# A change to a kernel

A Trainium2 kernel in Tile. Each change is traced through the code before it is run; then its result is given, and at the end why.

## The inputs

From the reference program:

~~~python
kernel_name = 'mk_seq_postln_d4_jaxref_r8_78e143'
~~~

The reference program's inputs, by name, type and shape:

~~~text
L0_attn_x: float32 [1, 1024, 256]
L0_attn_Wq: float32 [256, 2048]
L0_attn_Wk: float32 [256, 512]
L0_attn_Wv: float32 [256, 512]
L0_attn_Wo: float32 [2048, 256]
L0_attn_lam: float32 [16]
L0_ffn_Wr: float32 [256, 8]
L0_ffn_Wg: float32 [8, 256, 256]
L0_ffn_Wu: float32 [8, 256, 256]
L0_ffn_Wd: float32 [8, 256, 256]
L1_attn_Wq: float32 [256, 2048]
L1_attn_bq: float32 [2048]
L1_attn_Wk: float32 [256, 2048]
L1_attn_bk: float32 [2048]
L1_attn_Wv: float32 [256, 2048]
L1_attn_bv: float32 [2048]
L1_attn_Wo: float32 [2048, 256]
L1_attn_bo: float32 [256]
L1_ffn_w_gate_up: float32 [2048, 256]
L1_ffn_w_proj: float32 [256, 1024]
L2_attn_W_qkv: float32 [768, 256]
L2_attn_W_proj: float32 [256, 256]
L2_ffn_gate_W_packed: int32 [2048, 128]
L2_ffn_gate_scales: float32 [2048, 8]
L2_ffn_up_W_packed: int32 [2048, 128]
L2_ffn_up_scales: float32 [2048, 8]
L2_ffn_down_W_packed: int32 [256, 1024]
L2_ffn_down_scales: float32 [256, 64]
L3_attn_Wq: float32 [2048, 256]
L3_attn_Wk: float32 [512, 256]
L3_attn_Wv: float32 [512, 256]
L3_attn_Wo: float32 [256, 2048]
L3_attn_q_scale: float32 [128]
L3_attn_k_scale: float32 [128]
L3_ffn_router_w: float32 [64, 256]
L3_ffn_gate_up_proj: float32 [64, 128, 256]
L3_ffn_down_proj: float32 [64, 256, 64]
L3_ffn_shared_gate_w: float32 [64, 256]
L3_ffn_shared_up_w: float32 [64, 256]
L3_ffn_shared_down_w: float32 [256, 64]
L3_ffn_shared_expert_gate_w: float32 [1, 256]
~~~

## The kernel

This version passes the check below. Parts that the changes do not touch are left out, as marked.

~~~python
import math
from contextlib import ExitStack, contextmanager
import ml_dtypes
import numpy as np
import concourse.bass as bass
import concourse.tile as tile
from concourse import mybir
from concourse._compat import with_exitstack
from concourse.masks import make_causal_mask, make_identity
F32 = mybir.dt.float32
F32R = mybir.dt.float32r
BF16 = mybir.dt.bfloat16
# ... lines 13 to 17 left out
P = 128
T = 1024
NT = T // P
D = 256
NC = D // P
HALF = 512
# ... lines 24 to 26 left out
class Kit:
# ... lines 28 to 66 left out
    def bank(self):
        return self.tile("bank", [P, HALF])
# ... lines 69 to 76 left out
    def constants(self):
# ... lines 78 to 84 left out
        self.short_ident, self.short_causal = (
            const(n, [P, P], BF16) for n in ("short_ident", "short_causal")
        )
        nc.gpsimd.tensor_copy(self.short_ident, self.ident)
        nc.gpsimd.tensor_copy(self.short_causal, self.causal)
        self.ones = const("ones", [P, 1])
        nc.gpsimd.memset(self.ones, 1.0)
        self.blocks = const("blocks", [P, P], BF16)
        nc.gpsimd.memset(self.blocks, 0.0)
        for h in (0, 64):
            nc.gpsimd.memset(self.blocks[h : h + 64, h : h + 64], 1.0)
        iota = const("iota_i", [P, 8], I32)
        nc.gpsimd.iota(iota, pattern=[[1, 8]], base=0, channel_multiplier=0)
        self.iota8 = const("iota", [P, 8])
        nc.gpsimd.tensor_copy(self.iota8, iota)
        self.minus_half = const("minus_half", [P, 1])
        nc.gpsimd.memset(self.minus_half, -0.5)
        self.eps = {}
        for e in (LN_EPS, float(np.finfo(np.float32).eps), 1e-6, 128e-6):
            self.eps[e] = const(f"eps{len(self.eps)}", [P, 1])
            nc.gpsimd.memset(self.eps[e], e)
        self.x = self.tile("state", [P, NT, D], tag="x")
        self.xT = self.tile("state", [P, NC, PAD + T], tag="xT")
        nc.gpsimd.memset(self.xT[:, :, :PAD], 0.0)
    def catch_up(self):
        while self.later:
            self.later.pop(0)()
    def in_order(self, transfers=False):
        e = mybir.EngineType
        engines = {e.PE, e.Activation, e.DVE, e.Pool}
        return self.tc.manual_schedule(engines=engines | {e.SP} if transfers else engines)
    def xcols(self, c, lo, n):
        return self.xT[:, c, PAD + lo : PAD + lo + n]
    def project(self, out, weight, lo, n):
        for c in range(NC):
            self.nc.tensor.matmul(
                out, lhsT=weight(c), rhs=self.xcols(c, lo, n), start=c == 0, stop=c == NC - 1
            )
    def project_rows(self, out, weight, lo, n=P):
        for c in range(NC):
            self.nc.tensor.matmul(
                out, lhsT=self.xcols(c, lo, n), rhs=weight(c), start=c == 0, stop=c == NC - 1
            )
    def transpose_two(self, t, split=False, parts=None):
        ps = self.bank()
        for c in range(NC):
            for i in range(2):
                at = (c * 2 + i) * P
                cols = slice(c, D, 2) if split else slice(c * P, (c + 1) * P)
                self.nc.tensor.transpose(
                    ps[:, at : at + P], self.x[:, t + i, cols], self.ident
                )
        ps = ps.rearrange("p (c n) -> p c n", c=NC)
# ... lines 138 to 145 left out
        for half in range(2):
            self.norm_half(half)
    def norm_half(self, half):
        tiles = range(4 * half, 4 * half + 4)
# ... lines 150 to 163 left out
    def power(self, v, n, eps, scale=1.0, tag=None):
        r = self.tile("st", [P, n], tag=tag, bufs=tag and 4)
        self.nc.vector.tensor_scalar(r, v, scale, eps, ALU.mult, ALU.add)
        self.nc.gpsimd.tensor_tensor(r, r, self.minus_half.to_broadcast([P, n]), ALU.pow)
        return r
# ... lines 169 to 178 left out
    def add_rows(self, t, y):
        self.nc.vector.tensor_tensor(self.x[:, t, :], y, self.x[:, t, :], ALU.add)
    def exp_scores(self, scores, n, scale=None, masked=False):
        nc = self.nc
        if not masked:
            nc.vector.tensor_tensor(
                scores[:, n - P : n], scores[:, n - P : n], self.causal, ALU.add
            )
        st = self.tile("st", [P, 3])
        top, total, low = (st[:, i : i + 1] for i in range(3))
# ... lines 189 to 193 left out
        nc.scalar.activation(
            probs[:, :n], scores[:, :n], AF.Exp, bias=top,
            scale=1.0 if scale is None else scale, accum_out=total,
        )
        return probs, total
    def norm_probs(self, probs, n, total):
        self.nc.vector.reciprocal(total, total)
        self.nc.gpsimd.tensor_scalar(probs[:, :n], probs[:, :n], total, 1.0, ALU.mult, ALU.mult)
    def scores(self, query, key, n, masked=False):
# ... lines 203 to 209 left out
        if masked:
            self.nc.tensor.matmul(
                s[:, n - P : n], lhsT=self.short_ident, rhs=self.short_causal, start=False,
# ... lines 213 to 215 left out
    LAG = 3
    def ffn(self, chunks, count, hidden, before=iter(()), lag=LAG):
        nc = self.nc
        acc = [self.wide() for _ in range(NC)]
        held = {}
        def add_up(i, half):
            size, gate, up, down, more = held[i] if half == 0 else held.pop(i)
            if up is None:
                both = self.bank()
                self.project(both, gate, half * HALF, HALF)
                g, u = both[:size], both[size:]
            else:
                g, u = self.bank()[:size], self.bank()[:size]
                self.project(g, gate, half * HALF, HALF)
                next(before, None)
                self.project(u, up, half * HALF, HALF)
                next(before, None)
            h = hidden(g, u, half, more)
            for m in range(NC):
                nc.tensor.matmul(
                    acc[m][:, half * HALF : (half + 1) * HALF],
                    lhsT=down[:, m * P : (m + 1) * P], rhs=h, start=i == 0, stop=i == count - 1,
                )
        for i in range(count + lag):
            if i < count:
                held[i] = next(chunks)
                add_up(i, 0)
# ... lines 243 to 252 stand in the diff
        yT = [self.tile("p4", [P, HALF]) for _ in range(NC)]
        cols = slice(half * HALF, (half + 1) * HALF)
        for m in range(NC):
            (nc.scalar.copy if m else nc.vector.tensor_copy)(yT[m], acc[m][:, cols])
        for t in range(4 * half, 4 * half + 4):
            ps = self.bank()[:, :D]
            for m in range(NC):
                nc.tensor.transpose(
                    ps[:, m * P : (m + 1) * P], yT[m][:, t % 4 * P : (t % 4 + 1) * P], self.ident
                )
            if scale is None:
                self.add_rows(t, ps)
            else:
                nc.vector.scalar_tensor_tensor(
                    self.x[:, t, :], ps, scale[:, t % 4 : t % 4 + 1], self.x[:, t, :],
                    ALU.mult, ALU.add,
# ... lines 269 to 322 left out
class Pipe:
    LAG = 5
# ... lines 325 to 330 left out
    def then(self, steps):
        self.queued.append([self.LAG, steps])
    def unit(self, query, key, blocks, pair, slot, scale=None, masked=False):
        k = self.k
        before = self.norm()
# ... lines 336 to 340 left out
    def norm(self):
        while self.turning:
            self.left -= self.turn_on()
        before, self.first = self.first, None
# ... lines 345 to 355 left out
        for waiting in self.soon, self.queued:
# ... lines 357 to 383 left out
    def drain(self):
        while self.first or self.queued or self.rest or self.soon:
            self.turn(self.norm())
# ... lines 387 to 390 left out
def window_masks(k):
# ... lines 392 to 395 left out
        rows = slice(h * 64, h * 64 + 64)
# ... lines 397 to 409 left out
    k.same = k.tile("mask", [P, P], BF16, tag="same")
    for h in (0, 64):
        rows = slice(h, h + 64)
        nc.gpsimd.tensor_copy(
            k.same[rows].rearrange("p (a n) -> p a n", a=2),
            k.ident[rows, rows].unsqueeze(1).to_broadcast([64, 2, 64]),
        )
def attn0(k, a):
# ... lines 418 to 435 left out
    for pair in range(2):
        nc.sync.dma_start(
            out=lam[pair * 64 : pair * 64 + 64],
            in_=a["L0_attn_lam"].rearrange("(g p r) -> g p r", g=4, p=2)[:, pair, :]
            .unsqueeze(0).to_broadcast([64, 4, 2]),
# ... lines 441 to 443 left out
    def rotated(weight, half, first, second, scale):
        parts = []
        for i in range(2):
# ... lines 447 to 449 left out
            twice = ps.unsqueeze(1).to_broadcast([P, 2, HALF])
            by = table[:, :, half * HALF : (half + 1) * HALF]
            if scale == 1.0:
                nc.vector.tensor_tensor(t, twice, by, ALU.mult)
            else:
                nc.vector.scalar_tensor_tensor(t, twice, scale, by, ALU.mult, ALU.mult)
# ... lines 456 to 459 left out
        for rows, out in first:
            nc.gpsimd.tensor_tensor(out, x[rows, 0], y[rows, 1], ALU.subtract)
        for rows, out in second:
            nc.gpsimd.tensor_tensor(out, y[rows, 0], x[rows, 1], ALU.add)
        yield
    keys, queries = {}, {}
    def operands(g, half):
        heads = range(g, g + 2) if g % 2 == 0 else ()
        if half == 0:
            for j in heads:
# ... lines 470 to 472 left out
        if heads:
# ... lines 474 to 491 left out
        for pair in range(2):
# ... lines 493 to 496 left out
    odd, even = [], []
    wr = k.tile("const", [P, NC, 8], tag="wr")
    nc.sync.dma_start(out=wr, in_=a["L0_ffn_Wr"].rearrange("(c p) e -> p c e", p=P))
    k.moe_rows = k.tile("dram", [T, D], tag="moe_rows")
    k.chosen = k.tile("const", [P, 2, NT], tag="chosen")
    k.prob = k.tile("const", [P, 2, NT], tag="prob")
    def close(t):
        stats = k.tile("st", [P, 4, 2], tag="stats", bufs=2)
        for i in range(2):
            k.add_stats(t + i, stats)
        rstd = k.power(stats[:, t % 4 : t % 4 + 2, 1], 2, LN_EPS, tag="root")
        yield
        for i in range(2):
            k.norm_tile(t + i, stats, rstd[:, i : i + 1])
        nc.sync.dma_start(
            out=k.moe_rows[t * P : (t + 2) * P, :].rearrange("(t p) d -> p t d", p=P),
            in_=k.x[:, t : t + 2, :],
        )
        yield
        k.transpose_two(t)
        yield
        ps = k.bank()[:, :16].rearrange("p (t e) -> p t e", t=2)
        for i in range(2):
            k.project_rows(ps[:, i, :], lambda c: wr[:, c, :], (t + i) * P)
        logits, top = (k.tile("st", [P, 2, 8]) for _ in range(2))
        which = k.tile("st", [P, 2, 8], U32)
        nc.vector.tensor_copy(logits, ps)
        for i in range(2):
            nc.vector.max(top[:, i, :], logits[:, i, :])
            nc.vector.max_index(which[:, i, :], top[:, i, :], logits[:, i, :])
        for i in range(2):
            nc.vector.tensor_copy(k.chosen[:, i, t : t + 2], which[:, :, i])
        nc.vector.tensor_tensor(
            k.prob[:, 1, t : t + 2], top[:, :, 1], top[:, :, 0], ALU.subtract
        )
        yield
    closing = []
    def close_on():
        if closing and next(closing[0], k) is k:
            closing.pop(0)
    def make_values(t):
        vt = k.tile("v", [P, 512])
        ps = k.bank()
# ... lines 540 to 550 left out
    with k.in_order(transfers=True):
        for _ in operands(*runs[0]):
            pass
        units = [(g, t) for g in range(4) for t in range(NT)]
        ahead, made, outputs = iter(()), {}, {}
        for i in range(len(units) + 5):
            if i - 3 in made:
                made[i - 3] = attn0_turned(k, made[i - 3])
            if i < len(units):
                g, t = units[i]
                if t % 4 == 0:
                    for _ in ahead:
                        pass
                    at = i // 4 + 1
                    ahead = operands(*runs[at]) if at < len(runs) else iter(())
# ... lines 566 to 568 left out
                if g == 0:
                    make_values(t)
# ... lines 571 to 577 left out
            if i - 4 in made:
                g, t = units[i - 4]
# ... lines 580 to 586 left out
            if i >= 5 and units[i - 5][0] == 3 and units[i - 5][1] % 2:
                closing.append(close(units[i - 5][1] - 1))
        while closing:
            close_on()
def attn0_probs(k, t, g, queries, keys, lam):
    nc = k.nc
    sc = k.wide()
    for r in range(2):
        rows = slice(r * 64, r * 64 + 64)
        mask = k.near_first if t == 0 else k.near
        nc.tensor.matmul(
            sc[:, r * HALF : (r + 1) * HALF].rearrange("p (f b n) -> p f b n", f=2, b=2),
            lhsT=k.same[rows], rhs=mask[rows].unsqueeze(1).to_broadcast([64, 2, 2, P]),
# ... lines 600 to 613 left out
    top, total = st[:, 0, :], st[:, 1, :]
# ... lines 615 to 618 left out
    for r in range(2):
        for f in range(2):
            for b in range(2):
                at = r * 4 + f * 2 + b
                nc.scalar.activation(
                    e[:, r, f, b, :], sc[:, r, f, b, :], AF.Exp, bias=top[:, at : at + 1],
                    accum_out=total[:, at : at + 1],
                )
    yield
    by = total.rearrange("p (r f b) -> p r f b", r=2, f=2)
    factor, sums, norm = (st[:, 2 + i, :4].rearrange("p (r b) -> p r b", r=2) for i in range(3))
    nc.vector.reciprocal(factor, by[:, :, 1, :])
    nc.vector.tensor_tensor(factor, factor, by[:, :, 0, :], ALU.mult)
    nc.vector.tensor_tensor(
        factor, factor, lam[:, g, :].unsqueeze(2).to_broadcast([P, 2, 2]), ALU.mult
    )
    diff = k.tile("diff", [P, 2, 2, P])
    for r in range(2):
        for b in range(2):
            nc.vector.scalar_tensor_tensor(
                diff[:, r, b, :], e[:, r, 1, b, :], factor[:, r, b : b + 1], e[:, r, 0, b, :],
                ALU.mult, ALU.add,
# ... lines 641 to 645 left out
    nc.vector.scalar_tensor_tensor(norm, by[:, :, 0, :], 1e-6, sums, ALU.mult, ALU.add)
    norm = st[:, 4, :4]
    nc.vector.reciprocal(norm, norm)
    four = diff.rearrange("p r b n -> p (r b) n")
    nc.gpsimd.tensor_tensor(four, four, norm.unsqueeze(2).to_broadcast([P, 4, P]), ALU.mult)
    yield four
def attn0_turned(k, four):
# ... lines 653 to 658 left out
    for at in range(4):
        k.nc.sync.dma_start(
            out=pt[:, at].rearrange("p r b q -> p (r b q)"), in_=turned[at * 32 : at * 32 + 32]
# ... lines 662 to 672 left out
    oT = k.tile("ot", [P, 4, 2, 64])
# ... lines 674 to 691 left out
def ffn0(k, a):
# ... lines 693 to 696 left out
    rows = k.moe_rows
# ... lines 698 to 709 left out
    before, all_ones = (k.tile("route", [P, P], BF16, tag=n, bufs=1) for n in ("before", "ones"))
# ... lines 711 to 713 left out
        channel_multiplier=-1,
    )
    count = k.tile("route", [P, P], I32, tag="count", bufs=1)
    nc.gpsimd.iota(count, pattern=[[1, P]], base=0, channel_multiplier=0)
    cols = k.tile("route", [P, P], tag="cols", bufs=1)
    nc.gpsimd.tensor_copy(cols, count)
    part = k.tile("route", [P, 1], I32, tag="part", bufs=1)
    nc.gpsimd.iota(part, pattern=[[1, 1]], base=0, channel_multiplier=1)
    place = k.tile("route", [P, 1], tag="place", bufs=1)
    nc.gpsimd.tensor_copy(place, part)
    mine = k.tile("route", [P, 2, NT, 8], tag="mine", bufs=1)
    nc.vector.tensor_tensor(
        mine, cols[:, :8].unsqueeze(1).unsqueeze(1).to_broadcast([P, 2, NT, 8]),
        k.chosen.unsqueeze(3).to_broadcast([P, 2, NT, 8]), ALU.is_equal,
    )
    taken = small([P, NT + 1, 8], BF16)
    nc.vector.memset(taken[:, NT, :], 0.0)
    nc.vector.tensor_tensor(taken[:, :NT, :], mine[:, 0], mine[:, 1], ALU.add)
    rank = k.bank()[:, : (NT + 1) * 8].rearrange("p (t e) -> p t e", e=8)
    nc.tensor.matmul(
        rank, lhsT=before, rhs=taken, start=True, stop=False, skip_group_check=True
    )
    for t in range(NT):
        nc.tensor.matmul(
            rank[:, t + 1 :, :], lhsT=all_ones,
            rhs=taken[:, t, :].unsqueeze(1).to_broadcast([P, NT - t, 8]),
            start=False, stop=t == NT - 1, skip_group_check=True,
        )
    number = small([P, 8], I32)
    nc.vector.tensor_scalar(number, rank[:, NT, :], 127.0, None, ALU.add)
    nc.vector.tensor_scalar(number, number, 7, None, ALU.logical_shift_right)
    sums = [small([P, 16]) for _ in range(4)]
    for t in sums:
        nc.vector.memset(t[:, :8], 0.0)
    nc.vector.tensor_copy(sums[0][:, 8:], number)
    for i, by in enumerate((1, 2, 4)):
        nc.vector.tensor_tensor(
            sums[i + 1][:, 8:], sums[i][:, 8:], sums[i][:, 8 - by : 16 - by], ALU.add
        )
    ends, starts = sums[3][:, 8:], sums[3][:, 7:15]
    at = k.tile("route", [P, NT, 8], tag="at", bufs=1)
    nc.vector.scalar_tensor_tensor(
        at, starts.unsqueeze(1).to_broadcast([P, NT, 8]), float(P), rank[:, :NT, :],
        ALU.mult, ALU.add,
    )
    nc.vector.tensor_tensor(
        mine, mine, at.unsqueeze(1).to_broadcast([P, 2, NT, 8]), ALU.mult
    )
    slot = small([P, 2 * NT])
    nc.vector.tensor_reduce(slot, mine.rearrange("p k t e -> p (k t) e"), axis=AX.X, op=ALU.add)
    slots = k.tile("const", [P, 2 * NT], I32, tag="slots")
    nc.vector.tensor_copy(slots, slot)
    column, block = small([P, 2 * NT], I32), small([P, 2 * NT], I32)
    nc.vector.tensor_scalar(column, slots, 127, None, ALU.bitwise_and)
    nc.vector.tensor_scalar(block, slots, 7, None, ALU.logical_shift_right)
    is_column = k.tile("route", [P, 2 * NT, P], BF16, tag="is_column", bufs=1)
    is_block = k.tile("route", [P, 2, NT, 2, blocks], BF16, tag="is_block", bufs=1)
    hit = k.tile("route", [P, 2, NT, blocks], tag="hit", bufs=1)
    nc.vector.tensor_tensor(
        hit.rearrange("p k t b -> p (k t) b"),
        cols[:, :blocks].unsqueeze(1).to_broadcast([P, 2 * NT, blocks]),
        block.unsqueeze(2).to_broadcast([P, 2 * NT, blocks]), ALU.is_equal,
    )
    nc.vector.tensor_scalar(is_block[:, :, :, 0, :], hit, place, None, ALU.mult)
    for i in range(2):
        nc.vector.tensor_tensor(
            is_block[:, i, :, 1, :], hit[:, i],
            cols[:, :NT].unsqueeze(2).to_broadcast([P, NT, blocks]), ALU.mult,
        )
    ps = k.bank()[:, : 2 * blocks].rearrange("p (i b) -> p i b", i=2)
    for i in range(2 * NT):
        if i % 4 == 0:
            nc.vector.tensor_tensor(
                is_column[:, i : i + 4, :], cols.unsqueeze(1).to_broadcast([P, 4, P]),
                column[:, i : i + 4].unsqueeze(2).to_broadcast([P, 4, P]), ALU.is_equal,
            )
        nc.tensor.matmul(
            ps, lhsT=is_column[:, i, :], rhs=is_block[:, i // NT, i % NT],
            start=i == 0, stop=i == 2 * NT - 1,
        )
    passed = k.tile("route", [P, blocks, 7], tag="passed", bufs=1)
    nc.vector.tensor_tensor(
        passed, ends[:, :7].unsqueeze(1).to_broadcast([P, blocks, 7]),
        cols[:, :blocks].unsqueeze(2).to_broadcast([P, blocks, 7]), ALU.is_le,
    )
    expert = small([P, blocks])
    nc.vector.tensor_reduce(expert, passed, axis=AX.X, op=ALU.add)
    experts = k.tile("route", [P, blocks], I32, tag="experts", bufs=1)
# ... lines 802 to 805 left out
    nc.vector.scalar_tensor_tensor(tokens, ps[:, 1, :], float(P), low, ALU.mult, ALU.add)
# ... lines 807 to 809 left out
    nc.vector.tensor_scalar(p1, p2, 1.0, None, ALU.add)
# ... lines 811 to 814 left out
        taken_rows[b] = k.tile("rows", [P, D])
        k.gather(taken_rows[b], rows, tokens[:, b : b + 1])
    def two_transposes(x):
        ps = k.bank()[:, :D]
# ... lines 819 to 826 left out
        ps, x = k.bank(), xTs.pop(b)
# ... lines 828 to 833 left out
        nc.scalar.activation(s, ps[:, :D], AF.Silu)
        nc.vector.scalar_tensor_tensor(h, s, 7.0, ps[:, D:], ALU.min, ALU.mult)
        hs[b] = e, h
    def turned_hidden(b):
        e, h = hs.pop(b)
        hTs[b] = e, k.tile("hT", [P, NC, P])
        nc.scalar.copy(hTs[b][1], two_transposes(h))
    def down(b):
        e, h = hTs.pop(b)
        ps = k.bank()[:, :D]
        for c in range(NC):
            nc.tensor.matmul(
                ps, lhsT=h[:, c, :], rhs=wd[:, bass.ds(e, 1), c, :],
                start=c == 0, stop=c == NC - 1,
            )
        y = k.tile("y", [P, D])
        nc.scalar.copy(y, ps)
        nc.sync.dma_start(out=results[b * P : (b + 1) * P, :], in_=y)
    with k.in_order():
        turned(0)
        for b in range(blocks + 2):
            if b + 1 < blocks:
                turned(b + 1)
            if b < blocks:
                hidden(b)
            if 0 <= b - 1 < blocks:
                turned_hidden(b - 1)
            if 0 <= b - 2 < blocks:
                down(b - 2)
            tile_, late = divmod(b - 1, 2)
            if 0 <= tile_ < len(ternary_tiles):
                next(ternary_tiles[tile_], None)
                if not late and tile_ + 2 < len(ternary_tiles):
                    next(ternary_tiles[tile_ + 2])
    k.moe = results, slots, prob
def attn1(k, a):
    nc = k.nc
    k.pt_bufs, k.turned = {7: 2, 15: 2}, 15 * P
# ... lines 872 to 897 left out
    for _ in load(0):
        pass
    bo = k.tile("bv", [P, D], tag="bo", bufs=1)
    nc.sync.dma_start(out=bo, in_=a["L1_attn_bo"].unsqueeze(0).to_broadcast([P, D]))
# ... lines 902 to 904 left out
        ps = k.bank()[:, :256]
        k.project(ps, lambda c: wq[j // 4][:, c, (j % 4) * P : (j % 4 + 1) * P], g * 256, 256)
        out = queries[g].rearrange("p h (t j) -> p h t j", j=16)[:, :, :, j]
        ps = ps.rearrange("p (h t) -> p h t", h=4)
        nc.scalar.activation(out, ps, AF.Identity, bias=scaled_bq[:, j : j + 1], scale=scale)
    def make_keys(g, h, half):
        if half == 0:
            keys[g, h] = k.tile("k", [P, T])
        ps, at = k.bank(), 4 * g + h
        k.project(ps, lambda c: ws[g][0][:, c, h * P : (h + 1) * P], half * HALF, HALF)
        nc.scalar.activation(
            keys[g, h][:, half * HALF : (half + 1) * HALF], ps, AF.Identity,
            bias=bk[:, at : at + 1],
        )
    def make_values(g, t):
        vt = values[g, t] = k.tile("v", [P, 512])
        ps = k.bank()
        k.project_rows(ps, lambda c: ws[g][1][:, c, :], t * P)
        nc.scalar.copy(vt, ps)
    pieces = []
    for g in range(4):
        pieces += [(make_queries, g, j) for j in range(16)]
        pieces += [(make_keys, g, 0, 0)]
        pieces += [(make_values, g, t) for t in range(3)]
        pieces += [(make_keys, g, *at) for at in ((0, 1), (1, 0), (1, 1))]
        pieces += [(make_values, g, t) for t in range(3, 8)]
        pieces += [(make_keys, g, h, half) for h in (2, 3) for half in range(2)]
    done = set()
    def project_next():
        piece = pieces.pop(0)
        piece[0](*piece[1:])
        done.add(piece)
        return 512 * COLUMN if piece[0] is make_queries else 1024 * COLUMN
    def before_values(g, t):
        return 16 * g if t >= 3 else 16 * (g - 1)
    def ensure(*piece):
        while piece not in done:
            kind, g = pieces[0][:2]
            if kind is make_values:
                pipe.reach(before_values(*pieces[0][1:]))
            pipe.left -= project_next()
    def more():
        if not pieces or pieces[0][1] > now[0] + 1:
            return None
        kind, g, i = pieces[0][:3]
        if kind is not make_queries and len(ws.get(g, ())) < 3:
            return None
        if kind is make_keys and 4 * g + i > 4 * now[0] + now[1] + 4:
            return None
# ... lines 954 to 960 stand in the diff
            y = k.bank()[:, :D]
            for h in range(4):
                nc.tensor.matmul(
                    y, lhsT=outs[g, h, half][:, s * P : (s + 1) * P], rhs=ws[g][2][:, h, :],
                    start=h == 0, stop=h == 3,
                )
            k.add_rows(4 * half + s, y)
            if g == 0:
                k.add_rows(4 * half + s, bo)
            yield 4 * D * COLUMN
    def attend(g, h, half, pair, units):
        count = 4 * half + 2 * pair + 2
        ensure(make_values, g, count - 1)
        out = k.bank()[:, : 2 * P]
        for b in range(count):
            last = b == count - 1
# ... lines 977 to 983 stand in the diff
            outs[g, h, half][:, pair * 2 * P : (pair + 1) * 2 * P], out, AF.Identity,
# ... lines 985 to 991 stand in the diff
    gathered = []
    closing = {}
    def add_results(t):
        closing[t] = k.tile("st", [P, 4, 2], tag="stats", bufs=2)
        for j in (t, t + 1):
            for i in range(2):
                nc.vector.scalar_tensor_tensor(
                    k.x[:, j, :], gathered.pop(0), prob[:, i, j : j + 1], k.x[:, j, :],
                    ALU.mult, ALU.add,
                )
            k.add_stats(j, closing[t])
    def take_root(t):
        at = t % 4
        closing[t] = closing[t], k.rsqrt(closing[t][:, at : at + 2, 1], 2, LN_EPS)
    def close(t):
        for i in range(2):
            k.norm_tile(t + i, closing[t][0], closing[t][1][:, i : i + 1])
        k.transpose_two(t)
    beside, now = ffn2_weights(k, a), [0, 0]
    pipe = Pipe(k, 1.85, 0.36, more)
    with k.in_order(transfers=True):
        for t in range(NT):
            two = k.tile("ot", [P, 2, D])
            for i in range(2):
                gathered.append(two[:, i, :])
                k.gather(gathered[-1], results, slots[:, i * NT + t : i * NT + t + 1])
        for t, count in ((0, 0), (2, 3), (4, 4), (6, 5)):
            add_results(t)
            for i in range(count - 1):
                project_next()
            take_root(t)
            if count:
                project_next()
            close(t)
        for count, (g, h, half, s) in enumerate(units):
# ... lines 1027 to 1037 stand in the diff
            if s % 2 == 0:
                pipe.reach(count // 2 - 3)
                pair = Pair(k, (blocks, blocks + 1), on_pe=(g, h) == (3, 3))
            pipe.unit(
                queries[g][:, h, (blocks - 1) * P : blocks * P],
                lambda lo, n: keys[g, h][:, lo : lo + n], blocks, pair, s % 2,
                masked=g == 3,
            )
            if s % 2:
                pipe.then(attend(g, h, half, s // 2, pair))
            pipe.fill()
            for _ in range(2 if count % 4 == 3 else 1):
                next(beside, None)
        for _ in pipe.drain():
            pass
        for _ in beside:
            k.catch_up()
        k.catch_up()
def ternary(k, source, shape, out):
    nc = k.nc
    raw = k.tile("prep", shape, tag="raw", bufs=2)
    nc.sync.dma_start(out=raw, in_=source)
    raw = raw if len(shape) == 2 else raw.rearrange("p a b -> p (a b)")
# ... lines 1061 to 1064 left out
    nc.scalar.activation(size, raw, AF.Abs)
    nc.scalar.activation(sign, raw, AF.Sign)
    yield
    ps = k.bank()
    nc.tensor.matmul(ps, lhsT=k.blocks, rhs=size, start=True, stop=True)
# ... lines 1070 to 1073 left out
    nc.vector.tensor_tensor(size, size, mean, ALU.add)
# ... lines 1075 to 1078 left out
def ffn1_weights(k, a):
    k.ternary = []
    for j in range(2):
        for n in ("gate", "up", "down"):
            k.ternary.append(k.tile("dram", [P, 2, HALF], BF16, tag=f"ternary_{n}{j}"))
            for i in range(2):
                out = k.ternary[-1][:, i, :]
                if n == "down":
                    at = (4 * j + 2 * i) * P
                    rows = a["L1_ffn_w_proj"][at : at + 2 * P, :]
                    rows = rows.rearrange("(n p) h -> p n h", p=P)
                    yield ternary(k, rows, [P, 2, D], out)
                else:
                    at = (j + (2 if n == "up" else 0)) * 512
                    rows = a["L1_ffn_w_gate_up"][i * P : (i + 1) * P, at : at + 512]
                    yield ternary(k, rows, [P, 512], out)
def ffn1(k, a):
    nc = k.nc
    tiles = [k.reload(t, F32R) for t in k.ternary]
    xs = [k.tile("parts", [P, NC, T], F32R) for _ in range(2)]
    for t in range(0, NT, 2):
# ... lines 1100 to 1109 left out
    def add_up(i, half):
        gate, up, down = tiles[i // 4 * 3 : i // 4 * 3 + 3]
        cols = slice(i % 4 * P, (i % 4 + 1) * P)
        down = down.rearrange("p a (b h) -> p (a b) h", b=2)[:, i % 4, :]
        g, u = k.bank(), k.bank()
        project(g, gate[:, :, cols], half * HALF)
        project(u, up[:, :, cols], half * HALF)
        s, h, square = (k.tile("t2", [P, HALF]) for _ in range(3))
        nc.scalar.activation(s, g, AF.Silu)
        nc.vector.tensor_tensor(h, s, u, ALU.mult)
        parts = [k.tile("t2", [P, HALF], F32R) for _ in range(2)]
        k.split2(h, *parts)
        total = squares[:, half * HALF : (half + 1) * HALF]
        if i == 0:
            nc.gpsimd.tensor_tensor(total, h, h, ALU.mult)
        else:
            nc.scalar.activation(square, h, AF.Square)
            nc.gpsimd.tensor_tensor(total, total, square, ALU.add)
        for m in range(NC):
            for n, part in enumerate(parts):
                nc.tensor.matmul(
                    acc[m][:, half * HALF : (half + 1) * HALF],
                    lhsT=down[:, m * P : (m + 1) * P], rhs=part,
                    start=i == n == 0, stop=i == 7 and n == 1,
                )
    def finish(half):
        ps = k.bank()[:, :4]
        for i in range(4):
            at = (4 * half + i) * P
            nc.tensor.matmul(
                ps[:, i : i + 1], lhsT=squares[:, at : at + P], rhs=k.ones, start=True, stop=True
            )
        norm = k.rsqrt(ps, 4, float(np.finfo(np.float32).eps), 1.0 / 1024)
        k.add_ffn(acc, half, norm)
# ... lines 1144 to 1153 stand in the diff
    wq, wk, wv = (
        k.weights([P, NC, D], a[n].rearrange("(c p) f -> p c f", p=P))
        for n in ("L2_attn_Wq", "L2_attn_Wk", "L2_attn_Wv")
    )
    wo = k.weights([P, 4, D], a["L2_attn_W_proj"].rearrange("(h p) m -> p h m", p=P))
    odd, sides = (k.tile("const", [P, 1], tag=n) for n in ("odd", "sides"))
    nc.vector.tensor_reduce(odd, k.ident[:, 1::2], axis=AX.X, op=ALU.add)
    nc.vector.tensor_scalar(sides, odd, -2.0, 1.0, ALU.mult, ALU.add)
    ones = []
    for pair in range(2):
        mark = k.tile("st", [P, 1])
        nc.vector.tensor_reduce(
            mark, k.ident.rearrange("p (h i) -> p h i", h=2)[:, :, 2 * pair : 2 * pair + 2],
            axis=AX.XY, op=ALU.add,
        )
        ones.append(k.tile("tops", [P, P], F32R, tag=f"ones{pair}", bufs=1))
        nc.vector.tensor_copy(ones[-1], mark.to_broadcast([P, P]))
# ... lines 1171 to 1181 left out
    nc.gpsimd.tensor_copy(
        pick.rearrange("p (j i) -> p j i", i=32),
        k.ident[:, 16::32].unsqueeze(2).to_broadcast([P, 4, 32]),
# ... lines 1185 to 1192 left out
    found, ready = {}, set()
    projected, parts, placed, whole = {}, {}, {}, set()
    def project(*what):
        n, c, half = what
# ... lines 1197 to 1205 left out
    def split_low(*what):
# ... lines 1207 to 1211 left out
        whole.add(what)
    def place(n, ch, half):
        assert (n, ch // 2, half) in whole
        (t, shift), (c, i) = rows_of[n], divmod(ch, 2)
        ps = placed[n, ch, half] = k.wide().rearrange("p (i n) -> p i n", i=2)
        for pair in range(2):
            for part in range(2):
                at = 2 + (2 * i + pair) * P - part * shift
                nc.tensor.matmul(
                    ps[:, pair, :], lhsT=t[:, at : at + P], rhs=parts[n, c, half][part],
                    start=part == 0, stop=part == 1,
                )
    def take(copy, n, ch, half):
# ... lines 1225 to 1228 left out
        if n:
            ready.add((ch, half))
# ... lines 1231 to 1251 left out
        for _ in range(3):
            yield
        load_rows(*loads.pop(0))
    def load_rows(n, c, frm):
        for i in range(2):
# ... lines 1257 to 1260 left out
            if n:
                ready.add((2 * c + i, 1))
# ... lines 1263 to 1276 left out
    def rows(j, n=32):
        return slice(n * j, n * j + n)
    def maxima(ch, half, top):
        assert (ch, half) in ready
# ... lines 1281 to 1309 left out
        for pair in range(2):
            nc.vector.tensor_copy(both[:, :, :, 2 * pair + 1], both[:, :, :, 2 * pair])
        ps = k.wide()[:, :HALF]
# ... lines 1313 to 1316 left out
        nc.scalar.activation(high, ps, AF.Copy, scale=sides)
        nc.vector.scalar_tensor_tensor(tall, ps, odd, high.bitcast(F32), ALU.mult, ALU.add)
# ... lines 1319 to 1327 left out
        before = None
# ... lines 1329 to 1360 left out
    def finish(ch, half, out, outs):
        sums = k.tile("ot", [P, HALF])
# ... lines 1363 to 1369 left out
        for _ in range(4):
# ... lines 1371 to 1377 left out
        for _ in range(4):
            yield
        ps = k.wide()[:, :HALF]
        nc.tensor.matmul(ps, lhsT=pick, rhs=sums, start=True, stop=True)
        nc.vector.tensor_tensor(sums, sums, ps, ALU.mult)
        outs.append(sums)
# ... lines 1384 to 1387 left out
        for s in range(4):
            project_out(half, s, outs)
            yield
            k.add_stats(4 * half + s, stats)
        rstd = k.power(stats[:, :, 1], 4, LN_EPS)
        for _ in range(2):
# ... lines 1394 to 1401 left out
    def project_out(half, s, outs):
        y = k.bank()[:, :D]
        for i in range(4):
            nc.tensor.matmul(
                y, lhsT=outs[i][:, s * P : (s + 1) * P], rhs=wo[:, i, :],
# ... lines 1407 to 1409 left out
    def finish_last(out, outs):
        sums, inv = k.tile("ot", [P, HALF]), k.tile("ot", [P, HALF])
        outs.append(sums)
        nc.scalar.copy(sums, out)
        ps = k.bank()
        nc.tensor.matmul(ps, lhsT=pick, rhs=sums, start=True, stop=True)
        for s in range(4):
# ... lines 1417 to 1419 left out
            project_out(1, s, outs)
# ... lines 1421 to 1424 left out
    with k.in_order():
        units = [(ch, half) for half in range(2) for ch in range(4)]
        ahead = in_turn(*(maxima(*u, tops[i % 2]) for i, u in enumerate(units)))
# ... lines 1428 to 1444 left out
        for _ in range(2):
# ... lines 1446 to 1464 left out
        for _ in range(3):
            next(placing)
            next(ahead)
        outs, ending = {0: [], 1: []}, iter(())
        for ch, half in units:
# ... lines 1470 to 1483 left out
            if (ch, half) != units[-1]:
                ending = finish(ch, half, out, outs[half])
                next(ending)
        finish_last(out, outs[1])
def ffn2_weights(k, a):
# ... lines 1489 to 1503 left out
    def load_scales(j, n):
        scales = k.tile("prep", [P, HALF], tag="scales", bufs=1)
        if n != "down":
            rows = a[f"L2_ffn_{n}_scales"][:, j * 512 : (j + 1) * 512]
            nc.gpsimd.dma_start(out=scales, in_=rows.unsqueeze(1).to_broadcast([8, 16, 512]))
        for i in range(2 if n == "down" else 0):
            rows = a["L2_ffn_down_scales"][(2 * j + i) * 8 : (2 * j + i + 1) * 8, :]
            nc.gpsimd.dma_start(
                out=scales[:, i * D : (i + 1) * D],
                in_=rows.unsqueeze(1).to_broadcast([8, 16, D]),
# ... lines 1514 to 1519 left out
    for at, (j, n) in enumerate(work):
        after = work[at + 1] if at + 1 < len(work) else None
# ... lines 1522 to 1549 left out
def ffn2(k, a):
# ... lines 1551 to 1553 left out
    def chunks():
        for j in range(4):
            gate, up, down = (k.reload(t) for t in k.dequantized[3 * j : 3 * j + 3])
            down = down.rearrange("p i (n h) -> p i n h", n=2)
            for n in range(2):
                for i in range(2):
                    units = slice(n * 256 + i, (n + 1) * 256, 2)
                    yield (
                        P, lambda c, w=gate, s=units: w[:, c, s],
                        lambda c, w=up, s=units: w[:, c, s], down[:, i, n, :], None,
                    )
    def hidden(g, u, half, more):
        t, h = (k.tile("t2", [P, HALF]) for _ in range(2))
        nc.scalar.activation(t, g, AF.Square)
        nc.vector.tensor_scalar(t, t, 0.044715, 1.0, ALU.mult, ALU.add)
        nc.vector.tensor_tensor(t, g, t, ALU.mult)
        nc.scalar.activation(t, t, AF.Tanh, scale=0.7978845608028654)
        nc.vector.scalar_tensor_tensor(h, t, 1.0, g, ALU.add, ALU.mult)
# ... lines 1572 to 1574 left out
def attn3(k, a):
# ... lines 1576 to 1595 left out
    for _ in load(0):
# ... lines 1597 to 1604 left out
    def close(t):
        at = t % 4
        rstd = k.power(stats[t // 4][:, at : at + 2, 1], 2, LN_EPS, tag="root")
# ... lines 1608 to 1614 left out
        ps = k.bank()[:, :130].rearrange("p (t e) -> p t e", t=2)
# ... lines 1616 to 1618 left out
        low, total, inv, gate = (st[:, i, :] for i in range(4))
# ... lines 1620 to 1622 left out
        nc.vector.tensor_tensor(probs, logits, low.unsqueeze(2).to_broadcast(shape), ALU.add)
# ... lines 1624 to 1626 left out
        nc.vector.tensor_reduce(total, probs, axis=AX.X, op=ALU.add)
        nc.vector.reciprocal(inv, total)
        nc.vector.tensor_tensor(probs, probs, inv.unsqueeze(2).to_broadcast(shape), ALU.mult)
# ... lines 1630 to 1635 left out
        nc.vector.tensor_reduce(total, probs, axis=AX.X, op=ALU.add)
        nc.vector.reciprocal(inv, total)
        comb = k.tile("t2", [P, 2, 65])
        nc.vector.tensor_tensor(
            comb[:, :, :64], probs, inv.unsqueeze(2).to_broadcast(shape), ALU.mult
        )
        nc.vector.tensor_scalar(gate, gate, 1.0, None, ALU.add)
# ... lines 1643 to 1645 left out
        ps = k.bank()[:65, : 2 * P]
# ... lines 1647 to 1652 left out
        if k.closing and next(k.closing[0], k) is k:
            k.closing.pop(0)
    ones = k.tile("const", [P, 32], tag="ones32")
    nc.gpsimd.memset(ones, 1.0)
    raw, total, keys, values, queries, factors = {}, {}, {}, {}, {}, {}
    def make_rows(t):
        half = t // 4
        if t % 4 == 0:
            raw[half], total[half] = k.tile("raw", [P, 4, 512]), k.tile("st", [P, 16])
        ps = k.bank()
        k.project_rows(ps, lambda c: wk[:, c, :], t * P)
        rows = raw[half][:, t % 4, :]
        nc.scalar.copy(rows, ps)
        waste = k.tile("t2", [P, P], tag="waste", bufs=1)
        for h in range(4):
            nc.scalar.activation(
# ... lines 1669 to 1679 stand in the diff
            keys[h] = k.tile("k", [P, T])
        ps = k.bank()
        for t in range(4):
            nc.tensor.transpose(
                ps[:, t * P : (t + 1) * P], raw[half][:, t, h * P : (h + 1) * P], k.ident
            )
        nc.scalar.activation(
            keys[h][:, half * HALF : (half + 1) * HALF], ps, AF.Copy, scale=ks
        )
    def make_values(t):
        vt = values[t] = k.tile("v", [P, 512])
        ps = k.bank()
        k.project_rows(ps, lambda c: wv[:, c, :], t * P)
        nc.scalar.copy(vt, ps)
    squares = {}
    def make_queries(g, half, h):
        qt = queries[g, half, h] = k.tile("q", [P, HALF])
        ps = k.bank()
        k.project(ps, lambda c: ws[g][0][:, c, h * P : (h + 1) * P], half * HALF, HALF)
        nc.scalar.activation(qt, ps, AF.Copy, scale=qs)
        squares[h] = k.tile("t2", [P, HALF])
        nc.scalar.activation(squares[h], ps, AF.Square)
    added = {}
    def make_sums(g, half):
        ps = k.bank()
        for h in range(4):
            nc.tensor.matmul(
                ps[32 * h : 32 * h + 32], lhsT=ones, rhs=squares[h], start=True, stop=True
            )
        added[g, half] = k.tile("t2", [P, HALF], tag="sums", bufs=1)
        nc.scalar.copy(added[g, half], ps)
    def make_factors(g, half):
        sums, ps = added.pop((g, half)), k.bank()
        for s in range(4):
            nc.tensor.transpose(
# ... lines 1715 to 1729 stand in the diff
    pieces += [(make_factors, 0, 1)]
    for g in range(1, 4):
        for half in range(2):
            pieces += [(make_queries, g, half, h) for h in range(4)]
            pieces += [(make_sums, g, half), (make_factors, g, half)]
    measures = {make_keys: 0.5, norm_rows: 0.1, make_sums: 2.0, make_factors: 0.5}
    done = set()
    def project_next():
        piece = pieces.pop(0)
        piece[0](*piece[1:])
        done.add(piece)
        return measures.get(piece[0], 1024 * COLUMN)
    def ensure(*piece):
        while piece not in done:
            pipe.left -= project_next()
    def more():
        if not pieces or pieces[0][1:] in summed:
            return None
        if pieces[0][0] is make_sums:
            summed.append(pieces[0][1:])
        if pieces[0][0] in (make_queries, make_sums, make_factors):
            late = 2 * pieces[0][1] + pieces[0][2] > 2 * now[0] + now[1] // 4 + 2
            if late or pieces[0][1] not in ws:
                return None
        return project_next()
    outs = {}
    def attend(g, b, pair, units):
        ensure(make_values, b)
        out = k.bank()[:, : 2 * P]
        for i in range(b + 1):
            units.values(out, values[i][:, g * P : (g + 1) * P], i, i == b)
            if i % 4 == 3 and i < b:
                yield 8 * P * COLUMN
        if pair == 0:
            outs[g, b] = k.tile("ot", [P, HALF])
        oT = outs[g, b]
        nc.scalar.copy(oT[:, pair * 2 * P : (pair + 1) * 2 * P], out)
        pipe.pairs += 1
        if pair:
            pipe.soon.append([2, add_up(g, b, oT)])
        yield (b % 4 + 1) * 2 * P * COLUMN
    def add_up(g, b, oT):
        project_heads(k, b, oT, ws[g][1])
        if g == 3:
            if b % 4 == 0:
                stats[b // 4] = k.tile("st", [P, 4, 2], tag="stats", bufs=2)
            k.add_stats(b, stats[b // 4])
            if b % 2:
                k.closing.append(close(b - 1))
        yield 4 * D * COLUMN
    now, summed = [0, 0], []
    pipe = Pipe(k, 1.5, 0.36, more)
    with k.in_order(transfers=True):
        for g in range(4):
            for b in range(NT):
# ... lines 1785 to 1805 left out
        for _ in pipe.drain():
            close_on()
def ffn3(k, a):
    nc = k.nc
    def chunks():
        gu = wd = None
        for p in range(32):
# ... lines 1813 to 1816 left out
                        "(c p) f -> p c f", p=P
                    ),
                )
            if p % 4 == 0:
                wd = k.weights([P, 4, D], a["L3_ffn_down"][:, p * D : (p + 4) * D])
            at = (p % 2) * 256
            yield (
                P, lambda c, w=gu, s=slice(at, at + P): w[:, c, s],
                lambda c, w=gu, s=slice(at + P, at + 2 * P): w[:, c, s], wd[:, p % 4, :], p,
            )
        gu = k.weights([P, NC, P], a["L3_ffn_shared_gate_up"].rearrange("(c p) f -> p c f", p=P))
        wd = k.tile("w", [P, D])[64:]
        nc.sync.dma_start(out=wd, in_=a["L3_ffn_shared_down"])
        yield (64, lambda c: gu[:, c, :], None, wd, 32)
    def hidden(g, u, half, p):
        n = g.shape[0]
# ... lines 1833 to 1839 stand in the diff
        nc.vector.tensor_tensor(h, by, h, ALU.mult)
        return h
    k.ffn(chunks(), 33, hidden, (step for steps in k.closing for step in steps), lag=4)
STAGES = (attn0, ffn0, attn1, ffn1, attn2, ffn2, attn3, ffn3)
SCOPES = {
    attn0: dict(wide=2, mask=1, rope=1, k=6, v=16, q=4, t=4, e=3, diff=4, turned=2, pt=3, ot=3),
    ffn0: dict(wide=0, gu=1, wd=1, route=8, rows=6, xT=3, s=3, h=3, hT=3, y=4, prep=1),
    attn1: dict(q=2, k=5, v=11, pt=2, p4=2, turned=2, ot=7, bv=1, prep=1),
    ffn1: dict(p4=4, t2=15, parts=2),
    attn2: dict(wide=3, q=4, k=4, v=2, pt=3, ot=6, tops=2, parts=6),
    ffn2: dict(p4=3, t2=8),
    attn3: dict(q=12, k=4, v=8, pt=2, p4=2, turned=2, ot=3, t2=4, raw=2),
    ffn3: dict(p4=4, t2=8, by=8),
}
@with_exitstack
def four_layers(ctx: ExitStack, tc: tile.TileContext, a, out):
    k = Kit(ctx, tc)
    nc = tc.nc
# ... lines 1858 to 1864 stand in the diff
            if stage == attn1:
                k.layernorm()
    for half in range(2):
        nc.sync.dma_start(
            out=out[half * HALF : (half + 1) * HALF, :].rearrange("(t p) d -> p t d", p=P),
            in_=k.x[:, 4 * half : 4 * half + 4, :],
        )
def rope_tables():
    inv = (1.0 / 10000.0 ** (np.arange(0, 128, 2, dtype=np.float32) / np.float32(128))).astype(
        np.float32
    )
    angle = inv[:, None] * np.arange(T, dtype=np.float32)[None, :]
    cos, sin = np.cos(angle).astype(np.float32), np.sin(angle).astype(np.float32)
    return np.concatenate([cos, cos]), np.concatenate([sin, sin])
def laid_out(inputs):
    a = {n: np.asarray(v) for n, v in inputs.items()}
# ... lines 1881 to 1928 left out
~~~

## The check

Each version is built for the chip and then run in the instruction-level simulator with its race detector on. The run must end, and the outputs must be finite and agree with the reference within bounds. A version can fail by a data race, a semaphore race, a deadlock, NaN or inf, wrong values, a read of memory that it has not written, or a refusal by the build. The simulator fills memory that was never written with NaN and refuses most reads of bytes that still belong to an earlier tile. Tile gives a tile its slot at its first write; tiles of one tag take their slots in the order in which the code first writes them, while other ready work may be reordered; a deadlock over slots is found when the kernel is built.

## Change 1, to the kernel above

~~~diff
--- before.py
+++ after.py
@@ -243,10 +243,10 @@
             if i == lag - 1:
                 for _ in before:
                     pass
+            if i >= lag:
+                add_up(i - lag, 1)
             if i == count - 1:
                 self.add_ffn(acc, 0)
-            if i >= lag:
-                add_up(i - lag, 1)
         self.add_ffn(acc, 1)
     def add_ffn(self, acc, half, scale=None):
         nc = self.nc
@@ -954,7 +954,12 @@
         if kind is make_values and pipe.pairs < before_values(g, i):
             return None
         return project_next()
-    units = [(g, h, half, s) for g in range(4) for h in range(4) for half in range(2) for s in range(4)]
+    turns = [((0, 0), (0, 1), (1, 0), (1, 1))] * 3 + [((1, 1), (0, 0), (1, 0), (0, 1))]
+    units = [
+        (g, h, half, 2 * pair + i)
+        for g in range(4) for h in range(4) for half, pair in turns[g] for i in range(2)
+    ]
+    attended = set()
     outs = {}
     def add_up(g, half):
         for s in range(4):
@@ -977,7 +982,7 @@
             units.values(out, values[g, b][:, h * P : (h + 1) * P], b, last)
             if b % 4 == 3 and not last:
                 yield 8 * P * COLUMN
-        if pair == 0:
+        if (g, h, half) not in outs:
             outs[g, h, half] = k.tile("ot", [P, HALF])
         at = 4 * g + h
         nc.scalar.activation(
@@ -985,7 +990,8 @@
             bias=bv[:, at : at + 1],
         )
         pipe.pairs += 1
-        if (h, pair) == (3, 1):
+        attended.add((g, h, half, pair))
+        if h == 3 and (g, h, half, 1 - pair) in attended:
             pipe.soon.append([2, add_up(g, half)])
         yield ((count - 1) % 4 * 2 + 1) * P * COLUMN
     results, slots, prob = k.moe
@@ -1027,11 +1033,11 @@
             now[:] = g, h
             if count == 96:
                 pipe.base = 1.2
-            if (h, half) == (1, 0) and g < 3:
+            if g < 3 and (h, half) == (1, 0):
                 if s == 0:
                     loading = load(g + 1)
                 next(loading, None)
-            if s == 0:
+            if s % 2 == 0:
                 ensure(make_queries, g, 15)
                 ensure(make_keys, g, h, half)
             blocks = 4 * half + s + 1
@@ -1144,10 +1150,10 @@
     for i in range(8 + k.LAG):
         if i < 8:
             add_up(i, 0)
+        if i >= k.LAG:
+            add_up(i - k.LAG, 1)
         if i == 7:
             finish(0)
-        if i >= k.LAG:
-            add_up(i - k.LAG, 1)
     finish(1)
 def attn2(k, a):
     nc = k.nc
@@ -1669,11 +1675,12 @@
                 waste, rows[:, h * P : (h + 1) * P], AF.Square,
                 accum_out=total[half][:, t % 4 * 4 + h : t % 4 * 4 + h + 1],
             )
-    def norm_rows(half):
-        norm = k.power(total[half], 16, 1e-6, 1.0 / 128)
-        heads = raw[half].rearrange("p t (h d) -> p (t h) d", h=4)
+    def norm_rows(t):
+        half, at = t // 4, t % 4
+        norm = k.power(total[half][:, at * 4 : at * 4 + 4], 4, 1e-6, 1.0 / 128)
+        heads = raw[half][:, at, :].rearrange("p (h d) -> p h d", h=4)
         nc.gpsimd.tensor_tensor(
-            heads, heads, norm.unsqueeze(2).to_broadcast([P, 16, P]), ALU.mult
+            heads, heads, norm.unsqueeze(2).to_broadcast([P, 4, P]), ALU.mult
         )
     def make_keys(half, h):
         if half == 0:
@@ -1715,15 +1722,17 @@
                 ps[:, s * P : (s + 1) * P], sums[:, s * P : (s + 1) * P], k.ident
             )
         factors[g, half] = k.power(ps[:, ::32], 16, 128e-6, tag="factor")
-    pieces = [(make_rows, t) for t in range(4)]
+    pieces = [(make_rows, 0)]
+    for t in range(1, 4):
+        pieces += [(make_rows, t), (norm_rows, t - 1)]
     pieces += [(make_values, t) for t in range(4)]
-    pieces += [(norm_rows, 0)]
+    pieces += [(norm_rows, 3), (k.transpose_two, 4), (k.transpose_two, 6)]
     pieces += [(make_queries, 0, 0, h) for h in range(4)]
     pieces += [(make_sums, 0, 0)]
     pieces += [(make_keys, 0, h) for h in range(4)]
     pieces += [(make_factors, 0, 0)]
-    pieces += [(make_rows, t) for t in range(4, 8)] + [(norm_rows, 1)]
-    pieces += [(make_values, t) for t in range(4, 8)]
+    for t in range(4, 8):
+        pieces += [(make_rows, t), (make_values, t), (norm_rows, t)]
     pieces += [(make_queries, 0, 1, h) for h in range(4)]
     pieces += [(make_sums, 0, 1)]
     pieces += [(make_keys, 1, h) for h in range(4)]
@@ -1833,7 +1842,7 @@
         rows_of = slice(P - n, P)
         by = k.tile("by", [P, HALF])[rows_of]
         rows = k.factors[2 * p : 2 * p + n // 64, half * HALF : (half + 1) * HALF]
-        nc.sync.dma_start(out=by, in_=rows.unsqueeze(1).to_broadcast([n // 64, 64, HALF]))
+        nc.gpsimd.dma_start(out=by, in_=rows.unsqueeze(1).to_broadcast([n // 64, 64, HALF]))
         s, h = (k.tile("t2", [P, HALF])[rows_of] for _ in range(2))
         nc.scalar.activation(s, g, AF.Silu)
         nc.vector.tensor_tensor(h, s, u, ALU.mult)
@@ -1858,7 +1867,7 @@
     nc.sync.dma_start(out=k.x, in_=a["L0_attn_x"].rearrange("(t p) d -> p t d", p=P))
     for stage in STAGES:
         with k.scope(**SCOPES[stage]):
-            mine = {ffn0: (), attn1: (), ffn1: (), ffn2: (), attn2: (0, 2), ffn3: ()}
+            mine = {ffn0: (), attn1: (), ffn1: (), ffn2: (), attn2: (0, 2), attn3: (0, 2), ffn3: ()}
             for t in mine.get(stage, range(0, NT, 2)):
                 k.transpose_two(t)
             stage(k, a)
~~~

### Trace

1. The hunks in diff order.
   - `ffn`: `add_up(i - lag, 1)` now precedes `self.add_ffn(acc, 0)`. Touches `acc`, bank tiles, `held`.
   - `attn1` units: `turns` gives g=3 the order (half, pair) = (1,1), (0,0), (1,0), (0,1). Touches queries, keys, `Pair`, `ot`.
   - `attend`: `outs[g, h, half]` is made when absent, not at `pair == 0`. Tag `ot`.
   - `attend`: `attended` decides when `add_up(g, half)` is queued.
   - Unit loop: the load condition is reworded; `ensure` runs at `s % 2 == 0`.
   - `ffn1`: `add_up(i - k.LAG, 1)` precedes `finish(0)`. Touches `acc`, `squares`.
   - `attn3`: `norm_rows(t)` covers one tile, so `norm` has 4 columns, not 16.
   - `attn3` pieces: new order, plus `(k.transpose_two, 4)` and `(k.transpose_two, 6)`.
   - `ffn3`: the `by` load moves from `nc.sync` to `nc.gpsimd`.
   - `four_layers`: attn3 starts with transposes 0 and 2 only.

2. `ffn`. Does `add_ffn(acc, 0)` still see a finished half 0? At i = count-1, `add_up(count-1, 0)` has issued the matmul with `stop=i == count - 1`. The moved call is `add_up(count-1-lag, 1)`, which writes columns `HALF:2*HALF` of `acc`, and each half is 512 fp32, one 2 KiB bank per the Trainium skill's PSUM page. Its pop of `held` has the same index as before. For lag=3, `i - lag` is 0 at i=3 and count-1 at i=count+2, unchanged. Only the order of two independent pieces moves. Closed by the column slice of `acc`.

3. `ffn1`. The same question for `finish(0)`: `squares[:, 0:512]` is complete after `add_up(7, 0)`, which comes before it. The moved call writes columns 512 to 1023 of `squares` and the other halves of `acc`. Closed by `total = squares[:, half * HALF : (half + 1) * HALF]`.

4. `attn1`, g = 0..2. `turns` yields (0,0), (0,1), (1,0), (1,1), with `2 * pair + i` giving s = 0..3: the old sequence. `s % 2 == 0` repeats `ensure` at s=2, which finds its pieces in `done`. In `attend`, the first visit for a half is pair 0, so allocation is as before; `add_up` is queued when (h=3, pair=1) finishes with pair 0 in `attended`. These groups behave as before.

5. `attn1`, g = 3, inputs. The first unit is half 1, s=2, blocks=7, so `Pair(k, (7, 8))`. It needs queries, `ensure(make_keys, 3, 0, 1)`, and in `attend` `ensure(make_values, 3, 7)`. `pieces` for g=3 has queries, key (0,0), values 0..2, keys (0,1), (1,0), (1,1), then values 3..7, and `ensure` walks them in that order. Values 3..7 ask `pipe.reach(before_values(3, t))` = 48, the number of pairs in g = 0..2 (16 each). `attend(3, 0, 1, 1)` is pair 49, so 48 are done if earlier attends have finished. The body of `reach` is left out; nothing printed shows a fault here.

6. `attn1`, g = 3, slots of `ot`. How many `outs` tiles live at once? `SCOPES[attn1]` has `ot=7`. A tile `outs[g, h, half]` is read only by the matmuls of `add_up(g, half)`, with `lhsT=outs[g, h, half]` for h in 0..3, so it stays live until that runs.
   - Passing order, one g: h=0,1,2 make 6 tiles; (3, half 0) makes the 7th; after its pair 1, `add_up(g, 0)` is queued. Its four inputs are all written by activations already issued. The 8th tile, `outs[g, 3, 1]`, can wait for the release of `outs[g, 0, 0]` without a cycle. So 7 is exactly enough.
   - New order, g=3: for h=0, (1,1) makes `outs[3,0,1]`, (0,0) makes `outs[3,0,0]`; (1,0) and (0,1) fill the rest. h=1 and h=2 likewise: 6 tiles.
   - h=3: (1,1) makes `outs[3,3,1]`, the 7th. (0,0) makes `outs[3,3,0]`, the 8th. At this point `attended` holds (3,3,1,1), and once that activation is issued (3,3,0,0); neither half has both pairs, so `h == 3 and (g, h, half, 1 - pair) in attended` is false and no `add_up(3, ...)` exists yet.

7. Can the 8th tile get a slot anyway? The seven slots hold `outs[3,0..2,0]`, `outs[3,0..2,1]` and `outs[3,3,1]`; earlier `two` tiles and g=2 tiles could only add to the pressure. The earliest release is through `add_up(3, 1)`. It reads the whole of `outs[3,3,1]`, each matmul at s taking 128 of its 512 columns, and columns 0..255 are written by the activation of attend (1,0). The first write of `outs[3,3,0]` is the activation of attend (0,0), on the same ScalarE.

8. Could the activation of (1,0) run before that of (0,0)? The block is `with k.in_order(transfers=True)`, and `in_order` lists `e.Activation` in `manual_schedule(engines=...)`. `pipe.then` appends in unit order, (0,0) before (1,0). The attend for (0,0) has count = 2 and never reaches the mid-loop yield; (1,0) has count = 6 and yields once at b=3. Even if the left-out pipe lines stepped queued attends together, (0,0) would not fall behind. Under that `manual_schedule` order, a stalled activation holds everything written behind it on ScalarE.
   The cycle: activation (0,0) waits for an `ot` slot; the slot waits for the matmuls of `add_up(3, 1)` or `add_up(3, 0)`; these wait for the activation of (1,0) or (0,1); that one sits behind (0,0) on ScalarE. It closes on every schedule.

9. Does the opening gather loop contradict the slot count? There 8 tiles `two` are made with 7 slots. The 8th gather waits for `add_results(0)`, whose printed work is `nc.vector.scalar_tensor_tensor` and stats, needing only the first gather. The waiter there does not stand ahead of its own releaser, so that loop drains. The g=3 case differs because the releaser depends on ScalarE work queued behind the waiter.

10. `attn3` pieces. `norm_rows(t)` reads `total[half][:, at * 4 : at * 4 + 4]`, written by the four `accum_out` columns `t % 4 * 4 + h` of `make_rows(t)`, which precedes it in `pieces`. The shapes agree: `heads` is [P, 4, 128], `norm` is [P, 4]. The multiply on GpSimd reads and writes SBUF only. `make_keys(0, h)` comes after `norm_rows(3)`; `make_keys(1, h)` after `norm_rows(7)`.

11. `attn3` transposes. Columns 512..1023 of `xT` are written by `(k.transpose_two, 4)` and `(…, 6)`, before `(make_rows, 4)`. In `more`, `pieces[0][1:]` is `(4,)`, which cannot equal a two-element entry of `summed`; `measures.get` falls back to its default. Closed by the piece order.

12. `ffn3` load. `by` and the DRAM rows keep their shapes, and no transpose is asked, so the Pool queue may issue it. The DMA page of the Trainium skill requires waiting for the completion semaphore, which Tile supplies. Nothing found.

13. Weighing. Steps 2 to 5 and 10 to 12 show no fault in the printed lines. Steps 6 to 8 find an eighth live `ot` tile over seven slots, with the waiter ahead of its releaser on one in-order engine. It depends on no timing, and a slot deadlock is found when the kernel is built, before any value is compared. The forecast is a deadlock in `attn1` at `attend(3, 3, 0, 0, …)`.

Verdict before the run: it deadlocks (chance of passing: 4 in 100).

### Result

The version deadlocked.

~~~text
DeadlockException: Deadlock detected!
Tile w_1988_7882 (needed by I-7883, InstDMACopy from kernel.py::71) is waiting for a slot of tag 'w' of pool 'w' (bufs=10); all of that tag's slots are held by w_1428_5835, w_1828_7293, w_1829_7295, w_1830_7297, w_1831_7299, w_1832_7301, w_1833_7303, w_1985_7876, w_1986_7878, w_1987_7880.
Tile ot_1805_7162 (needed by I-7163, InstActivation from kernel.py::988) is waiting for a slot of tag 'ot' of pool 'ot_830' (bufs=7); all of that tag's slots are held by ot_1653_6613, ot_1669_6676, ot_1704_6800, ot_1712_6825, ot_1753_6967, ot_1760_6991, ot_1801_7144.
If the tiles on a line above must be live at the same time, raise bufs= for their tag or give some of them another tag.
  line 1934, in kernel: with tile.TileContext(nc) as tc:
~~~

## Trying a fix

Steps 6 to 8 found it: `ot_1805_7162`, awaited at line 988, is the eighth tile over `bufs=7`; the `w` line likely follows from it. A repair must complete one half at h=3 before opening the other. Reordering that head alone needs no more SBUF.

~~~diff
--- before.py
+++ after.py
@@ -955,8 +955,11 @@
             return None
         return project_next()
-    turns = [((0, 0), (0, 1), (1, 0), (1, 1))] * 3 + [((1, 1), (0, 0), (1, 0), (0, 1))]
+    turns = [((0, 0), (0, 1), (1, 0), (1, 1))] * 3 + [
+        ((1, 1), (0, 0), (1, 0), (0, 1)), ((1, 1), (1, 0), (0, 0), (0, 1))
+    ]
     units = [
         (g, h, half, 2 * pair + i)
-        for g in range(4) for h in range(4) for half, pair in turns[g] for i in range(2)
+        for g in range(4) for h in range(4) for half, pair in turns[g + (g == h == 3)]
+        for i in range(2)
     ]
     attended = set()
~~~

The seventh tile, `outs[3, 3, 1]`, is now filled by (1,1) and (1,0) before (0,0) writes the eighth, so `add_up(3, 1)` needs no activation behind the waiter. The new risk is two large pairs in a row against `pt=2`, in left-out `Pair` and `Pipe` code; the boundary from g=2 to g=3 already puts three large pairs together and the message names no `pt` tile. A fault in `attn3`, hidden so far, weighs about as much. Chance of passing: 77 in 100.

The patched version passed the check.

The run confirms the `ot` cause, and the `w` wait went with it; the patched version was not run on a chip. The patch cures the fault for the check and gives up the alternation of halves at g=3, h=3 alone. "A repair must complete one half" is too strong, since an eighth `ot` slot, if it fits, would end the wait too. Where `Pipe` places the matmuls of `add_up(3, 1)` among the later work is left out, so only the run shows that no other wait closes there. The other hunks passed together; none was tested alone.

## Why change 1 failed

The deciding rule comes from the code and the statement of the check: a tile takes its slot at its first write, and under `k.in_order(transfers=True)` that write cannot wait for a release that depends on later work of its own engine. Before the change, half 0 of the last head ended and had its `add_up` queued before `outs[g, 3, 1]` was first written.

On a chip. The build stops while the instructions are being ordered, so no program exists and nothing reaches a chip.

The trace in hindsight. The forecast was right, by the real cause. Steps 6 to 8 decided it.

Step 9 is false in "needing only the first gather". `add_results(0)` pops four gathers, for j = 0 and 1 with i = 0 and 1, and freeing the first `two` tile alone takes two of them. "The 8th gather" is wrong too: each tile takes two gathers, so the first to wait for the eighth tile's slot is the fifteenth. The conclusion that the loop drains stands.

Step 13 is false in "the waiter ahead of its releaser on one in-order engine". The releasing matmuls of `add_up` run on TensorE; what stands behind the waiter on ScalarE is an activation that they need, as step 8 says.

Steps 5 and 8 leaned on left-out `Pipe` lines. The result supports step 8's order, because the stalled instruction is an activation of `attend` with seven `ot` tiles held.

The patched version keeps the other hunks of the change (`ffn`, `ffn1`, `attn3`, the `ffn3` load) and passed, so the check found no fault in them together, as steps 2, 3 and 10 to 12 expected. It also keeps the new order for h = 0, 1 and 2 of g=3, so the order is harmful to the slots only where the seventh and eighth tiles are made.

To carry over. When a change reorders units whose output tiles are freed by a later reader, replay the new order and count live tiles against `bufs` at each first write, checking whether the freeing reader depends on work queued behind that write.
